# A change to a kernel

A Trainium2 kernel in raw Bass. Each change is traced through the code before it is run; then its result is given, and at the end why.

## The inputs

From the reference program:

~~~python
kernel_name = 'mk_gnn_preln_d4_gnn_r64_e9a030'
~~~

The reference program's inputs, by name, type and shape:

~~~text
x: float32 [100000, 128]
src: int32 [25000]
dst: int32 [25000]
edge_attr_128: float32 [25000, 128]
edge_attr_2: float32 [25000, 2]
L0_gnn_W_gea: float32 [128, 128]
L0_gnn_W_lin: float32 [128, 128]
L0_gnn_gamma: float32 [128]
L0_gnn_beta: float32 [128]
L1_gnn_W_lin: float32 [128, 128]
L1_gnn_att: float32 [4, 32]
L1_gnn_W_eb: float32 [4, 1]
L1_gnn_bias: float32 [128]
L1_gnn_W_res: float32 [128, 128]
L2_gnn_W: float32 [128, 384]
L3_gnn_W_l: float32 [128, 128]
L3_gnn_W_r: float32 [128, 128]
L3_gnn_b_l: float32 [128]
~~~

## The kernel

This version passes the check below. Parts that the changes do not touch are left out, as marked.

~~~python
import concourse.bass as bass
from concourse import mybir
from contextlib import ExitStack, contextmanager
f32 = mybir.dt.float32
bf16 = mybir.dt.bfloat16
i32 = mybir.dt.int32
ALU = mybir.AluOpType
ACT = mybir.ActivationFunctionType
AX = mybir.AxisListType
P = 125
J = 8
B = P * J
C = 128
H = 4
HC = C // H
# ... lines 16 to 19 left out
SLOPE = 0.2
NST = 4
NH = 3
START = 64
FIRST = 16
FAR = 1e30
# ... lines 26 to 63 left out
def gnn_program(nc, x, src_pt, dst_pt, run_last, run_last_before, run_end_before, dst_next_pt, src_row, dst_row, dst_prev_row,
                edge_attr, edge_attr2_pt, w_gea, w_lin0, w_lin0_t, gamma, beta, w_lin1, att, w_eb, bias1, w_res1,
                w_self2, w_fwd2, w_bwd2, w_l3, w_r3, b_l3, out):
    N, E = x.shape[0], edge_attr.shape[0]
    NB, EIT, T = N // B, E // B, E // P
    assert NB * B == N and EIT * B == E and NB == 4 * EIT
    CW = C + 1
    PE_, DV, AC, GP, SP_ = nc.tensor, nc.vector, nc.scalar, nc.gpsimd, nc.sync
    def dram(name, shape, dt=f32):
        return nc.dram_tensor(name, shape, dt, kind="Internal").ap()
    slot_of = dram("slot_of", [N, 1], i32)
# ... lines 75 to 78 left out
    apart_row = dram("apart_row", [1, E])
# ... lines 80 to 98 left out
        sem = nc.alloc_semaphore(name)
# ... lines 100 to 103 left out
    def sem_of(ctx, name):
        return ctx.enter_context(cleared_semaphore(name))
    def dma_sem(ctx, name):
        sem = sem_of(ctx, name)
# ... lines 108 to 111 left out
        for sem in primed:
# ... lines 113 to 117 left out
        for n, sem in enumerate(fresh):
# ... lines 119 to 125 left out
    def keep(name, shape, dt=f32):
        return top.enter_context(nc.sbuf_tensor(name, shape, dt))
# ... lines 128 to 138 left out
    src_i = keep("src_i", [P, T], i32)
    dst_i = keep("dst_i", [P, T], i32)
    R = J + 1
# ... lines 142 to 156 left out
    with ExitStack() as ctx:
        def tile(name, shape, dt=f32):
            return ctx.enter_context(nc.sbuf_tensor(name, shape, dt))
# ... lines 160 to 171 left out
        after, after_col = tile("after", [1, EIT + 1]), tile("after_col", [EIT, 1])
# ... lines 173 to 234 left out
            def step(ins):
                n[0] += 1
                ins.then_inc(dve, 1)
                v.wait_ge(dve, START + n[0])
# ... lines 239 to 289 left out
    def pipeline(eng, period, steps, count=EIT, tail=0):
        steps = sorted(((s // period, s % period, r, what) for s, r, what in steps), key=lambda t: t[1:3])
        first, last = min(t[0] for t in steps), max(t[0] for t in steps)
        def peeled(n):
            for back, _, _, what in steps:
                if 0 <= n - back < count:
                    what(eng, n - back)
        for n in range(first, last):
            peeled(n)
        end = max(last, count + first - tail)
        if end > last:
            with eng.Fori(last, end) as i:
                for back, _, _, what in steps:
                    what(eng, i - back if back else i)
        for n in range(end, count + last):
            peeled(n)
    class Stage:
        def __init__(self, ctx, tag, units, when=None, period=None, gram_bank=None, banks=4):
# ... lines 308 to 467 left out
    class Tick:
# ... lines 469 to 487 left out
        def place(self, stage, at, before=None, back=1):
# ... lines 489 to 516 left out
        def load(self, sp, i):
# ... lines 518 to 526 left out
        def moves(self, at={}):
            s = self.stage
            steps = [(s.when[self.k[0]] + 3 - s.period, 0, self.load)]
            last = at.get("store", (s.when[self.k[3]] + 3, 0))
            return steps + ([(*last, self.store)] if self.s_stored is not None else [])
    def wait_sw(pool, sem, value):
        pool.wait_ge(sem, value)
        pool.sem_inc(pool_passed, 1)
    def wait_sp(sp, sem, value):
        sp.wait_ge(sem, value)
        sp.sem_inc(sp_passed, 1)
    def gather(to, table, index):
        return GP.indirect_dma_start(out=to, out_offset=None, in_=table,
                                     in_offset=bass.IndirectOffsetOnAxis(ap=index, axis=0))
    def scatter(table, index, of, limit):
        return GP.indirect_dma_start(out=table, out_offset=bass.IndirectOffsetOnAxis(ap=index, axis=0), in_=of,
                                     in_offset=None, bounds_check=limit, oob_is_err=False)
# ... lines 544 to 547 left out
    def bcast_row(t, i, n):
        return t[:, bass.ds(i * B, B)].to_broadcast([n, B])
    class Chain:
        def __init__(self, sem, steps):
            self.sem, self.steps, self.n, self.i, self.eng = sem, steps, 0, None, None
        def start(self, eng, i):
            assert self.n in (0, self.steps), self.n
            self.eng, self.i, self.n = eng, i, 0
            return self.step
        def step(self, ins):
            self.n += 1
            assert self.n <= self.steps
            ins.then_inc(self.sem, 1)
            self.eng.wait_ge(self.sem, self.i * self.steps + (self.n + START))
        def passed(self, eng, i):
            eng.wait_ge(self.sem, i * self.steps + (self.steps + START))
    NAMED = HALF
    class Runs:
        def __init__(self, ctx, tag, V, width, drow, s_row, carry_bank, banks, stored=None):
# ... lines 567 to 585 left out
        def load(self, sp, i):
# ... lines 587 to 594 left out
        def take_rows(self, v, i):
# ... lines 596 to 599 left out
        def equalities(self, v, i):
# ... lines 601 to 650 left out
    with ExitStack() as ctx:
# ... lines 652 to 655 left out
        t_bank, c_bank = (ctx.enter_context(nc.psum_tensor("A_" + n, [128, 512], f32)) for n in ("T", "carry"))
# ... lines 657 to 667 left out
        st = Stage(ctx, "A", [uU, grams[0], uV, *grams[1:]], gram_bank=gram_bank, banks=3)
        pl = st.plan
        gate = tile("gate", [P, J, C])
        V = tile("V", [P, J, 2 * C])
        junk = tile("junk", [P, J, P])
        upper = tile("upper", [P, P])
        drow, srow = tile("drow", [P, B], i32), tile("srow", [P, B], i32)
# ... lines 675 to 684 left out
        src8, dst8 = tile("src8", [P, J], i32), tile("dst8", [P, J], i32)
        once8, slot8 = tile("once8", [P, NAMED], i32), tile("slot8", [P, NAMED], i32)
        s_upper, s_set = sem_of(ctx, "A_upper_set"), sem_of(ctx, "A_constants_set")
        s_gl, s_dr, s_sr = sem_of(ctx, "A_gate_loaded"), sem_of(ctx, "A_dst_row"), sem_of(ctx, "A_src_row")
# ... lines 689 to 692 left out
        runs = Runs(ctx, "A", V, 2 * C, drow, s_dr, c_bank[:, 0:2 * C], [t_bank], stored=s_eqst)
# ... lines 694 to 698 left out
        s_cols, s_map = sem_of(ctx, "A_source_columns"), dma_sem(ctx, "A_slot_named")
# ... lines 700 to 704 left out
        def _(pool):
# ... lines 706 to 727 left out
            def fetch_targets(pool, i):
                pool.wait_ge(s_v, FIRST + i * (16 * J))
                GP.tensor_copy(dst8[:, :], dst_i[:, bass.ds(i * J, J)]).then_inc(s_cols2, 1)
# ... lines 731 to 733 left out
                for j in range(J):
                    gather(xv[:, j, :], x[:, :], dst8[:, j:j + 1]).then_inc(s_v, 16)
# ... lines 736 to 738 left out
            pool.wait_ge(s_map, FIRST + 16 * NAMED * EIT)
        @block.sync
        def _(sp):
# ... lines 742 to 754 left out
            def load_targets(sp, i):
                wait_sp(sp, runs.s_eq, START + i)
                sp.dma_start(drow[:, :], bcast_row(dst_row, i, P)).then_inc(s_dr, 16)
            def load_sources(sp, i):
                wait_sp(sp, s_cnt, START + i)
                sp.dma_start(srow[:, :], bcast_row(src_row, i, P)).then_inc(s_sr, 16)
# ... lines 761 to 787 left out
        def _(v):
# ... lines 789 to 796 left out
            def repeats(v, i):
# ... lines 798 to 808 left out
                DV.scalar_tensor_tensor(out=once_i[:, bass.ds(i * J, J)], in0=again[:, bass.ds(i * J, J)],
                                        scalar=float(N), in1=s8[:, :], op0=ALU.mult, op1=ALU.add).then_inc(s_once, 1)
            def add_h(v, i, k, to, x_, s_stored):
                v.wait_ge(s_stored, START + i * 32)
                v.wait_ge(st.s_norm, START + i * (2 * pl.n) + 2 * k + 2)
                DV.tensor_tensor(to[:, :, :], x_[:, :, :], st.h[k % NH][:, :, 0:C], ALU.add).then_inc(st.s_xh, 1)
            def add_u(v, i):
                add_h(v, i, kU, a0b["S"], xu, s_sta["S"])
            def end_u(v, i):
                v.wait_ge(s_gate, START + i + 1)
                for half in range(2):
                    ps = st.part(v, i, kU, half, 1)
                    sl = slice(half * HALF, half * HALF + HALF)
                    DV.tensor_tensor(V[:, sl, C:2 * C], ps, V[:, sl, 0:C], ALU.mult).then_inc(st.s_done["D"], 1)
# ... lines 823 to 833 left out
            def finish(v, i):
# ... lines 835 to 841 left out
                DV.tensor_tensor(hh[:, :, :], agg[:, :, :], yb["D"][:, :, :], ALU.add).then_inc(s_ag, 1)
# ... lines 843 to 851 left out
        def _(a):
            a.wait_ge(s_set, START + 1)
            def gates(a, i):
                a.wait_ge(s_gl, START + i * 32 + 32)
                runs.used(a, i)
                AC.activation(V[:, :, 0:C], gate[:, :, :], ACT.Sigmoid).then_inc(s_gate, 1)
# ... lines 858 to 864 left out
            def squares(a, i):
# ... lines 866 to 868 left out
                AC.activation(sq_y[:, :, :], yb["D"][:, :, :], ACT.Square).then_inc(s_sq, 1)
            def keep_sums(g):
                def do(a, i):
# ... lines 872 to 877 left out
                    AC.activation(to[:, :, C:2 * C], bank[:, :, C:2 * C], ACT.Copy).then_inc(runs.s_total, 1)
# ... lines 879 to 901 left out
    with ExitStack() as ctx:
# ... lines 903 to 910 left out
        step_ = sem_of(ctx, "N_dve_step")
# ... lines 912 to 926 left out
        def _(a):
            a.wait_ge(step_, START + VAR_STEP)
            AC.activation(col[:, 5:6], col[:, 4:5], ACT.Sqrt, bias=col[:, 11:12]).then_inc(s_std, 1)
# ... lines 930 to 934 left out
        def _(v):
            n = [0]
            def step(ins):
                n[0] += 1
                ins.then_inc(step_, 1)
                v.wait_ge(step_, START + n[0])
# ... lines 941 to 972 left out
    with ExitStack() as ctx:
# ... lines 974 to 976 left out
        tick = Tick(x0, final, s_x0, None, 0)
        st = Stage(ctx, "W", tick.units, period=5)
# ... lines 979 to 993 left out
    with ExitStack() as ctx:
        tile = lambda n, s, d=f32: ctx.enter_context(nc.sbuf_tensor("B_" + n, s, d))
        sem = lambda n: sem_of(ctx, "B_" + n)
# ... lines 997 to 1007 left out
        bn_step = {k: Chain(sem("bn_step_" + k), 2) for k in "DS"}
# ... lines 1009 to 1011 left out
        s_cols, s_map = sem("source_columns"), dma_sem(ctx, "B_source_named")
        s_lcols, s_lmap = sem("lead_columns"), dma_sem(ctx, "B_lead_named")
        tick = Tick(x0, final, s_x0, s_fin, 3)
# ... lines 1015 to 1021 left out
        st = Stage(ctx, "B", [uS, t3, t2, t1, uT, t0, uD])
        kS, kT, kD = 0, 4, 6
        tick.place(st, (1, 2, 3, 5))
# ... lines 1025 to 1028 left out
        def _(pool):
            prime(pool)
            LATE = J - NAMED
            def name_sources(pool, i):
                pool.wait_ge(s_map, FIRST + i * (16 * LATE))
                GP.tensor_copy(lead8[:, 0:LATE], once_i[:, bass.ds(i * J + NAMED, LATE)]).then_inc(s_cols, 1)
                GP.tensor_copy(slot8[:, 0:LATE], slot_v[:, bass.ds(i * J + NAMED, LATE)]).then_inc(s_cols, 1)
                wait_sw(pool, s_cols, START + i * 2 + 2)
                for n in range(LATE):
                    wait_sw(pool, s_map, FIRST + i * (16 * LATE) + 16 * n)
                    scatter(slot_of[:, :], lead8[:, n:n + 1], slot8[:, n:n + 1], N - 1).then_inc(s_map, 16)
            pipeline(pool, 1, [(0, 0, name_sources)])
            pool.wait_ge(s_map, FIRST + 16 * LATE * EIT)
            def name_leads(pool, i):
                pool.wait_ge(s_lmap, FIRST + i * (16 * J))
                GP.tensor_copy(lead8[:, :], lead_i[:, bass.ds(i * J, J)]).then_inc(s_lcols, 1)
                GP.tensor_copy(slot8[:, :], slot_e[:, bass.ds(i * J, J)]).then_inc(s_lcols, 1)
                wait_sw(pool, s_lcols, START + i * 2 + 2)
                for j in range(J):
                    scatter(slot_of[:, :], lead8[:, j:j + 1], slot8[:, j:j + 1], N - 1).then_inc(s_lmap, 16)
            pipeline(pool, 1, [(0, 0, name_leads)])
            pool.wait_ge(s_lmap, FIRST + 16 * T)
        @block.sync
        def _(sp):
            def load(k, unit):
# ... lines 1054 to 1072 left out
            n = st.period
            pipeline(sp, n, tick.moves() + [(kS + 3 - n, 1, load("S", kS)), (kD + 3 - n, 1, load("D", kD)),
# ... lines 1075 to 1079 left out
        def _(v):
            def start(k):
                def do(v, i):
                    step = bn_step[k].start(v, i)
                    v.wait_ge(s_in[k], START + i * 64 + 64)
                    mul = bn_mul[:, :].unsqueeze(1).to_broadcast([P, J, C])
                    add = bn_add[:, :].unsqueeze(1).to_broadcast([P, J, C])
                    step(DV.tensor_tensor(yb[k][:, :, :], yb[k][:, :, :], mul, ALU.mult))
                    step(DV.tensor_tensor(yb[k][:, :, :], yb[k][:, :, :], add, ALU.add))
                    DV.scalar_tensor_tensor(out=a0b[k][:, :, :], in0=yb[k][:, :, :], scalar=0.0, in1=a0b[k][:, :, :],
                                            op0=ALU.max, op1=ALU.add).then_inc(s_x1[k], 1)
                return do
            def end(k, unit, to, s_stored):
                def do(v, i):
                    v.wait_ge(s_stored, START + i * 32)
                    for half in range(2):
                        ps = st.part(v, i, unit, half, 1)
                        DV.tensor_tensor(halves(to, half), ps, halves(a0b[k], half), ALU.add)\
                            .then_inc(st.s_done["D"], 1)
                return do
            pipeline(v, st.period, st.vector({kS: end("S", kS, x2s, s_xst), kD: end("D", kD, res, s_rst), **tick.ends()},
                                           {("end", 0): (3, 0.5), ("stats", 1): (0, 1.5), ("stats", 2): (2, 2.5),
                                            ("stats", 6): (6, 2.5)})
                     + [(kS - 1, 3, start("S")), (kD - 1, 3, start("D"))])
        @block.scalar
        def _(a):
            def proj(k, unit):
                def do(a, i):
                    a.wait_ge(s_pst[k], START + i * 32)
                    st.copy_part(a, i, unit, 0, pj[k])
                return do
            def second(a, i):
                for half in range(2):
                    for q in range(3):
                        if half == 0:
                            a.wait_ge(s_2st[q], START + i * 32)
                        bank = st.part(a, i, kT, half, q)
                        AC.activation(halves(part2[q], half), bank, ACT.Copy).then_inc(st.s_done["A"], 1)
            pipeline(a, st.period, st.scalar({kS: proj("S", kS), kD: proj("D", kD), kT: second}, {("std", 1): (1, 1.5)}))
        @block.tensor
        def _(pe):
            pipeline(pe, st.period, st.tensor())
    clear_semaphores()
    with ExitStack() as ctx:
        tile = lambda n, s, d=f32: ctx.enter_context(nc.sbuf_tensor("C_" + n, s, d))
        sem = lambda n: sem_of(ctx, "C_" + n)
        psum = lambda n, w=512: ctx.enter_context(nc.psum_tensor("C_" + n, [128, w], f32))
# ... lines 1127 to 1139 stand in the diff
        ones_h = tile("ones_h", [H, P])
        att_b, eb_b = tile("att_b", [P, C]), tile("eb_b", [P, H])
        lg, ls, ew, mf = (tile(n, [P, J, H]) for n in ("lg", "ls", "ew", "mf"))
        red8 = tile("red8", [P, J])
        JH = J * H
        arg, ex = tile("arg", [P, 3 * JH + H]), tile("ex", [P, 3 * JH + H])
        den, gd, ed = (tile(n, [P, J, H]) for n in ("den", "gd", "ed"))
        resb, x2b = tile("resb", [P, J, C]), tile("x2b", [P, J, C])
        part2 = [tile(f"part2{n}", [P, J, C]) for n in range(3)]
        src8, pu8 = tile("src8", [P, J], i32), tile("pu8", [P, J], i32)
        ss8, sd8 = tile("ss8", [P, J], i32), tile("sd8", [P, J], i32)
        t_bank, r_bank = psum("T"), psum("R")
        l_bank = psum("L")
# ... lines 1153 to 1164 stand in the diff
                  ready=lambda v, i: v.wait_ge(s_x2, START + i + 1))
        st = Stage(ctx, "C", tick.units + [uD], period=6, when=[0, 1, 2, 3, 5], banks=3)
# ... lines 1167 to 1223 stand in the diff
            def store_x2(sp, i):
                wait_sp(sp, s_x2, START + i + 1)
                split_load(sp, own(x2t["D"], i), x2b, s_xst)
            def store_parts(sp, i):
# ... lines 1228 to 1234 stand in the diff
        @block.vector
        def _(v):
            runs.clear()
            DV.memset(ones_h[:, :], 1.0)
            DV.memset(apart[:, B:B + 1], -FAR)
            DV.memset(f_last[:, :], -FAR).then_inc(s_set, 1)
            v.wait_ge(s_set, START + 1)
            v.wait_ge(s_con, START + 16)
            v.wait_ge(s_con2, START + 16)
            heads = lambda t: t.rearrange("p j (h c) -> p j h c", c=HC)
            spread = lambda t: t.unsqueeze(3).to_broadcast([P, J, H, HC])
            a_row = att_b[:, :].unsqueeze(1).to_broadcast([P, J, C])
            e_row = eb_b[:, :].unsqueeze(1).to_broadcast([P, J, H])
            part = lambda t, n: t[:, n * JH:(n + 1) * JH].rearrange("p (j h) -> p j h", h=H)
# ... lines 1249 to 1258 stand in the diff
                step(DV.tensor_tensor(z[:, :, :], z[:, :, :], a_row, ALU.mult))
                step(DV.tensor_reduce(lg[:, :, :], heads(z[:, :, :]), AX.X, ALU.add))
# ... lines 1261 to 1284 stand in the diff
                DV.tensor_copy(f_last[:, :], F[:, B - 1:B])
                DV.tensor_scalar(f_diag[:, :], ident[0:H, 0:H], f_diff[:, 0:1], None, ALU.mult).then_inc(s_G, 1)
            def exponents(v, i):
                step = ch["exponents"].start(v, i)
                v.wait_ge(s_lg, START + i + 1)
                v.wait_ge(s_ls, START + i + 1)
                v.wait_ge(s_R, START + i + 1)
                m = part(r_bank[0:P, :], 0)
                step(DV.tensor_tensor(mf[:, :, :], m, ls[:, :, :], ALU.max))
                DV.tensor_tensor(part(arg, 0), lg[:, :, :], m, ALU.subtract)
                DV.tensor_tensor(part(arg, 1), m, mf[:, :, :], ALU.subtract)
                DV.tensor_tensor(part(arg, 2), ls[:, :, :], mf[:, :, :], ALU.subtract)
                DV.tensor_scalar(arg[:, 3 * JH:], r_bank[0:P, JH:JH + H], 0.0, None, ALU.min).then_inc(s_arg, 1)
            def values(v, i):
                v.wait_ge(s_ex, START + i + 1)
                DV.tensor_tensor(heads(V[:, :, 0:C]), heads(pu[:, :, :]), spread(part(ex, 0)), ALU.mult)
                DV.tensor_copy(V[:, :, C:CH], part(ex, 0))
                f, kept = ex[0:R, 3 * JH:3 * JH + H], runs.kept
                DV.tensor_tensor(kept[:, C:CH], kept[:, C:CH], f, ALU.mult)
                before = kept[:, 0:C].rearrange("p (h c) -> p h c", c=HC)
                DV.tensor_tensor(before, before, f.unsqueeze(2).to_broadcast([R, H, HC]), ALU.mult).then_inc(s_V, 1)
            def finish(v, i):
                step = ch["finish"].start(v, i)
                g, es, total = part(ex, 1), part(ex, 2), runs.total[:, :, C:CH]
                runs.ready(v, i)
                step(DV.tensor_tensor(den[:, :, :], total, g, ALU.mult))
                step(DV.tensor_tensor(den[:, :, :], den[:, :, :], es, ALU.add))
                step(DV.tensor_scalar(den[:, :, :], den[:, :, :], 1e-12, None, ALU.max))
# ... lines 1313 to 1335 stand in the diff
                    AC.activation(lgT[:, n * (B // 2):(n + 1) * (B // 2)], l_bank[0:H, 0:B // 2], ACT.Copy)\
                        .then_inc(s_lgT, 1)
                return do
            def exponentials(a, i):
                a.wait_ge(s_arg, START + i + 1)
                AC.activation(ex[:, :], arg[:, :], ACT.Exp).then_inc(s_ex, 1)
            def second(a, i):
                for half in range(2):
                    for q in range(3):
                        if half == 0:
                            a.wait_ge(s_2st[q], START + i * 32)
                        bank = st.part(a, i, kD, half, q)
                        AC.activation(halves(part2[q], half), bank, ACT.Copy).then_inc(st.s_done["A"], 1)
            def keep_first(a, i):
# ... lines 1350 to 1356 stand in the diff
        def _(pe):
            pe.wait_ge(s_set, START + 1)
            def turn_logits(half):
                def do(pe, i):
                    pe.wait_ge(s_lg, START + i + 1)
                    pe.wait_ge(s_lgT, START + i * 2 + half)
                    for j in range(HALF):
                        ins = PE_.transpose(l_bank[0:H, j * P:(j + 1) * P], lg[:, half * HALF + j, :], ident[0:P, 0:P])
                    ins.then_inc(s_lT, 1)
                return do
            def turn_maxima(pe, i):
                pe.wait_ge(s_G, START + i + 1)
                pe.sem_inc(pe_passed, 1)
                for j in range(J):
                    PE_.transpose(r_bank[0:P, j * H:(j + 1) * H], G[:, j * P:(j + 1) * P], ident[0:H, 0:H])
                PE_.matmul(r_bank[0:P, JH:JH + H], ones_h[:, :], f_diag[:, :], start=True, stop=True).then_inc(s_R, 1)
            def carry(pe, i):
                pe.wait_ge(s_V, START + i + 1)
                runs.carry(pe, i)
            pipeline(pe, st.period, st.tensor({("turn", 1): (3, -0.5)})
                     + [(-2, -1, turn_logits(0)), (-2, 0.5, turn_logits(1)), (1, -0.5, turn_maxima), (2, -1, carry), (2, 2, runs.sums(0)),
                        (3, -0.25, runs.sums(1)), (3, 2, runs.sums(2))])
    clear_semaphores()
    with ExitStack() as ctx:
        tile = lambda n, s, d=f32: ctx.enter_context(nc.sbuf_tensor("D_" + n, s, d))
        sem = lambda n: sem_of(ctx, "D_" + n)
        psum = lambda n: ctx.enter_context(nc.psum_tensor("D_" + n, [128, 512], f32))
# ... lines 1384 to 1387 left out
        drow, srow = tile("drow", [P, B], i32), tile("srow", [P, B], i32)
        s8, rc8 = tile("s8", [P, J], i32), tile("rc8", [P, J])
        idx, apart = tile("idx", [P, T], i32), tile("apart", [P, T])
        idx_lo, idx_hi = tile("idx_lo", [P, HALF], i32), tile("idx_hi", [P, HALF], i32)
        from8, to8 = tile("from8", [P, J], i32), tile("to8", [P, J], i32)
        selfb, meanb, sumb = tile("selfb", [P, J, C]), tile("meanb", [P, J, C]), tile("sumb", [P, J, C])
        GROUPS = [range(0, 2), range(2, 5), range(5, 8)]
        t_bank, b_bank = psum("T"), [psum(f"B{n}") for n in range(len(GROUPS))]
# ... lines 1396 to 1399 left out
        s_dr, s_sr, s_sl, s_eq = sem("dst_row"), sem("src_row"), sem("self_loaded"), sem("equalities_ready")
        s_B, s_Bs = sem("back_in_psum"), sem("back_kept")
        runs = Runs(ctx, "D", fu, CW, drow, s_dr, b_bank[0][:, 2 * CW:3 * CW], [t_bank])
        s_idx, s_sum, s_sst = sem("back_index_step"), sem("self_plus_mean"), sem("stored_self")
        ticks = [Tick(x0[k], final[k], s_x0[k], s_fin[k], 3 + 2 * EIT + k, 2, f"_{k}") for k in range(2)]
        st = Stage(ctx, "D", ticks[0].units + ticks[1].units, when=[0, 1, 2, 3, 5, 6, 7, 8], period=10, banks=2)
# ... lines 1406 to 1408 left out
        ch = {n: Chain(sem("step_" + n), c) for n, c in (("source", 1), ("finish", 3))}
# ... lines 1410 to 1412 left out
        def _(pool):
            prime(pool)
            pool.wait_ge(s_set, START + 2)
            def add_back(pool, i, j, index):
                pool.wait_ge(s_add, i * (16 * J) + (16 * j + FIRST))
                pool.sem_inc(s_freed, 1)
                GP.indirect_dma_start(out=back[:, :], in_=bs[:, j, :], in_offset=None, compute_op=ALU.add,
                                      out_offset=bass.IndirectOffsetOnAxis(ap=index, axis=0)).then_inc(s_add, 16)
            def source_half(pool, i, fetches, adds):
                if fetches:
                    pool.wait_ge(s_fu, FIRST + i * (16 * J))
                    GP.tensor_copy(from8[:, :], slot_s[:, bass.ds(i * J, J)]).then_inc(s_from, 1)
                    wait_sw(pool, s_from, START + i + 1)
                    wait_sw(pool, runs.s_sum, START + i * runs.n)
                if adds:
                    GP.tensor_copy(idx_hi[:, :], idx[:, bass.ds(i * J + (HALF - 2 * J), HALF)]).then_inc(s_hi, 1)
                    wait_sw(pool, s_hi, i + (START - 1))
                for j in range(J):
                    if fetches:
                        gather(fu[:, j, 0:C], fwd2[:, :], from8[:, j:j + 1]).then_inc(s_fu, 16)
# ... lines 1433 to 1436 left out
            def target_half(pool, i, fetches, adds):
                if fetches:
                    pool.wait_ge(s_bv, FIRST + i * (16 * J))
                    GP.tensor_copy(to8[:, :], slot_d[:, bass.ds(i * J, J)]).then_inc(s_to, 1)
                    wait_sw(pool, s_to, START + i + 1)
                    wait_sw(pool, s_B, START + i * len(GROUPS))
                if adds:
                    GP.tensor_copy(idx_lo[:, :], idx[:, bass.ds(i * J - J, HALF)]).then_inc(s_lo, 1)
                    wait_sw(pool, s_lo, START + i)
                for j in range(J):
                    if fetches:
                        gather(bv[:, j, 0:C], bwd2[:, :], to8[:, j:j + 1]).then_inc(s_bv, 16)
# ... lines 1449 to 1455 left out
            with pool.Fori(2, EIT) as i:
# ... lines 1457 to 1461 left out
            pool.wait_ge(s_add, FIRST + 16 * T)
        @block.sync
        def _(sp):
            def load_indices(sp, i):
                wait_sp(sp, runs.s_eq, START + i)
                wait_sp(sp, s_eq, START + i)
                sp.dma_start(drow[:, :], bcast_row(dst_row, i, P)).then_inc(s_dr, 16)
                sp.dma_start(srow[:, :], bcast_row(src_row, i, P)).then_inc(s_sr, 16)
# ... lines 1470 to 1480 left out
        def _(v):
# ... lines 1482 to 1485 left out
            DV.tensor_tensor(apart[:, :], pads[:, 0:1].to_broadcast([P, T]), slot_s[:, :], ALU.subtract).then_inc(s_idx, 1)
            v.wait_ge(s_idx, START + 1)
            DV.tensor_tensor(apart[:, :], apart[:, :], again[:, :], ALU.mult).then_inc(s_idx, 1)
            v.wait_ge(s_idx, START + 2)
            DV.tensor_tensor(idx[:, :], apart[:, :], slot_s[:, :], ALU.add).then_inc(s_set, 1)
            def same_source(v, i):
# ... lines 1492 to 1495 left out
                DV.tensor_tensor(Q[:, :, :], by_tile(srow), to_rows(s8), ALU.is_equal).then_inc(s_eq, 1)
            def finish(v, i):
# ... lines 1498 to 1505 left out
                DV.tensor_tensor(sumb[:, :, :], meanb[:, :, :], selfb[:, :, :], ALU.add).then_inc(s_sum, 1)
# ... lines 1507 to 1526 left out
        def _(pe):
            pe.wait_ge(s_set, START + 1)
            def carry(pe, i):
                pe.wait_ge(s_fu, FIRST + i * (16 * J) + 16 * J)
                pe.wait_ge(s_Bs, i * len(GROUPS) + (1 - len(GROUPS) + START))
                runs.carry(pe, i)
            def backs(pe, i):
                pe.wait_ge(s_bv, FIRST + i * (16 * J) + 16 * J)
                pe.wait_ge(s_eq, START + i + 1)
# ... lines 1536 to 1543 left out
    with ExitStack() as ctx:
        tile = lambda n, s, d=f32: ctx.enter_context(nc.sbuf_tensor("E_" + n, s, d))
        sem = lambda n: sem_of(ctx, "E_" + n)
        x2b = {k: tile("x2" + k, [P, J, C]) for k in "DS"}
# ... lines 1548 to 1562 left out
        st = Stage(ctx, "E", units, when=[0, 2], period=4)
        kk = {"D": 0, "S": 1}
        pl = st.plan
        ch = {k: Chain(sem("dve_step_" + k), 4) for k in "DS"}
# ... lines 1567 to 1569 left out
        def _(pool):
            prime(pool)
            pool.wait_ge(s_idx, START + 2)
            def put(pool, i):
                pool.wait_ge(s_out, FIRST + i * (16 * J))
                GP.tensor_copy(put8[:, :], outs[:, bass.ds(i * J, J)]).then_inc(s_put, 1)
# ... lines 1576 to 1580 left out
            pool.wait_ge(s_out, FIRST + 16 * T)
        @block.sync
        def _(sp):
            def load(k, base):
# ... lines 1585 to 1603 left out
        def _(v):
            def start(k):
                def do(v, i):
                    step = ch[k].start(v, i)
                    v.wait_ge(s_in[k], START + i * 96 + 96)
                    step(DV.tensor_scalar(rc8[k][:, :], backb[k][:, :, C], 1.0, None, ALU.max))
                    step(DV.reciprocal(rc8[k][:, :], rc8[k][:, :]))
                    step(DV.tensor_tensor(backb[k][:, :, 0:C], backb[k][:, :, 0:C],
                                          rc8[k][:, :].unsqueeze(2).to_broadcast([P, J, C]), ALU.mult))
                    step(DV.tensor_tensor(selfb[k][:, :, :], selfb[k][:, :, :], backb[k][:, :, 0:C], ALU.add))
                    n = kk[k]
                    v.wait_ge(st.s_norm, i * (2 * pl.n) + (2 * n + 2 - 2 * pl.n + START))
                    v.wait_ge(st.s_done["D"], i * pl.by["D"] + pl.taken("D", n, 1, 1, back=1))
                    DV.scalar_tensor_tensor(out=x3b[k][:, :, :], in0=selfb[k][:, :, :], scalar=0.0, in1=x2b[k][:, :, :],
                                            op0=ALU.max, op1=ALU.add).then_inc(s_x3[k], 1)
                return do
            def end(k):
                def do(v, i):
# ... lines 1622 to 1624 left out
                    else:
                        v.wait_ge(s_out, FIRST + i * (16 * J))
# ... lines 1627 to 1631 left out
            DV.tensor_tensor(far[:, :], slot_s[:, :], slot_v[:, :], ALU.not_equal).then_inc(s_idx, 1)
            v.wait_ge(s_idx, START + 1)
            DV.scalar_tensor_tensor(out=outs[:, :], in0=far[:, :], scalar=float(N), in1=src_i[:, :],
                                    op0=ALU.mult, op1=ALU.add).then_inc(s_idx, 1)
# ... lines 1636 to 1647 left out
    with ExitStack() as ctx:
        tile = lambda n, s, d=f32: ctx.enter_context(nc.sbuf_tensor("F_" + n, s, d))
        sem = lambda n: sem_of(ctx, "F_" + n)
        pu = tile("pu", [P, J, CW])
        drow = tile("drow", [P, B], i32)
# ... lines 1653 to 1656 left out
        c_bank = ctx.enter_context(nc.psum_tensor("F_carry", [128, 512], f32))
        s_pu, s_out = dma_sem(ctx, "F_src_rows"), dma_sem(ctx, "F_rows_written")
        s_set, s_from, s_lead, s_dr, s_ld = (sem(n) for n in (
            "constants_set", "slots_copied", "leads_copied", "dst_row", "x4_D_loaded"))
        s_res = sem("rows_ready")
        runs = Runs(ctx, "F", pu, CW, drow, s_dr, c_bank[:, 0:CW], t_banks)
        ch = {n: Chain(sem("step_" + n), c) for n, c in (("finish", 3),)}
# ... lines 1664 to 1666 left out
        def _(pool):
            prime(pool)
            pool.wait_ge(s_set, START + 1)
            def fetch(pool, i):
                runs.used(pool, i)
                pool.wait_ge(s_pu, FIRST + i * (16 * J))
                GP.tensor_copy(from8[:, :], slot_s[:, bass.ds(i * J, J)]).then_inc(s_from, 1)
                wait_sw(pool, s_from, START + i + 1)
                for j in range(J):
                    gather(pu[:, j, 0:C], proj3[:, :], from8[:, j:j + 1]).then_inc(s_pu, 16)
            def put(pool, i):
                pool.wait_ge(s_out, FIRST + i * (16 * J))
                GP.tensor_copy(lead8[:, :], lead_i[:, bass.ds(i * J, J)]).then_inc(s_lead, 1)
# ... lines 1680 to 1684 left out
            pool.wait_ge(s_out, FIRST + 16 * T)
        @block.sync
        def _(sp):
            with sp.Fori(0, EIT) as i:
                wait_sp(sp, runs.s_eq, START + i)
                sp.dma_start(drow[:, :], bcast_row(dst_row, i, P)).then_inc(s_dr, 16)
# ... lines 1691 to 1693 left out
        def _(v):
            runs.clear()
            DV.memset(pu[:, :, C:CW], 1.0).then_inc(s_set, 1)
            v.wait_ge(s_set, START + 1)
            def finish(v, i):
# ... lines 1699 to 1705 left out
                v.wait_ge(s_out, FIRST + i * (16 * J))
                DV.tensor_tensor(outb[:, :, :], meanb[:, :, :], x4d[:, :, :], ALU.add).then_inc(s_res, 1)
# ... lines 1708 to 1716 left out
        def _(pe):
            pe.wait_ge(s_set, START + 1)
            def add_up(pe, i):
                pe.wait_ge(s_pu, FIRST + i * (16 * J) + 16 * J)
# ... lines 1721 to 1745 left out
    before = np.concatenate([none, ends[:-1, J - 1]])[None, :]
# ... lines 1747 to 1765 left out
~~~

## The check

Each version is built for the chip and then run in the instruction-level simulator with its race detector on. The run must end, and the outputs must be finite and agree with the reference within bounds. A version can fail by a data race, a semaphore race, a deadlock, NaN or inf, wrong values, a read of memory that it has not written, or a refusal by the build. The simulator fills memory that was never written with NaN and refuses most reads of bytes that still belong to an earlier tile.

## Change 1, to the kernel above

~~~diff
--- before.py
+++ after.py
@@ -1127,13 +1127,11 @@
         x0, final = tile("x0", [P, J, C]), tile("final", [P, J, C])
         s_x0, s_fin = sem("x_block"), sem("out_stored")
         pu, pv = tile("pu", [P, J, C]), tile("pv", [P, J, C])
-        pv_kept = tile("pv_kept", [P, J, C])
-        z, mixed = tile("z", [P, J, C]), tile("mixed", [P, J, C])
+        pv_kept = tile("pv_kept", [P, 2 * J, C])
+        z, zs, zf, mixed = (tile(n, [P, J, C]) for n in ("z", "zs", "zf", "mixed"))
         CH = C + H
         V = tile("V", [P, J, CH])
-        drow = tile("drow", [P, B], i32)
-        drow4, dprev = tile("drow4", [H, B], i32), tile("dprev", [H, B], i32)
-        s_seg, s_dr4 = sem("segments_ready"), sem("segment_rows")
+        s_apart = sem("boundaries_loaded")
         apart = tile("apart", [H, B + 1])
         lgT, F, G = tile("lgT", [H, B]), tile("F", [H, B]), tile("G", [H, B])
         f_last, f_diff, f_diag = tile("f_last", [H, 1]), tile("f_diff", [H, 1]), tile("f_diag", [H, H])
@@ -1153,12 +1151,12 @@
         s_con, s_con2, s_set = sem("att_loaded"), sem("eb_loaded"), sem("constants_set")
         s_pu, s_pv, s_slots = (dma_sem(ctx, "C_" + n) for n in ("src_rows", "dst_rows", "slots_fetched"))
         s_cols, s_src, s_tgt = sem("slots_copied"), sem("sources_copied"), sem("targets_copied")
-        s_dr, s_rl = sem("index_rows"), sem("res_loaded")
+        s_dr, s_rl = sem("equalities_loaded"), sem("res_loaded")
         s_lg, s_ls, s_kept = sem("logits_ready"), sem("self_logits_ready"), sem("pv_kept")
         s_lT, s_lgT, s_G, s_R = sem("logits_turned"), sem("logits_row_ready"), sem("maximum_ready"), sem("maximum_turned")
         s_arg, s_ex, s_V = sem("exponents_ready"), sem("exp_ready"), sem("values_ready")
         s_x2 = sem("x2_ready")
-        runs = Runs(ctx, "C", V, CH, drow, s_dr, r_bank[:, 64:64 + CH], [t_bank])
+        runs = Runs(ctx, "C", V, CH, None, s_dr, r_bank[:, 64:64 + CH], [t_bank])
         s_xst, s_2st = sem("stored_x2"), [sem(f"stored_part2{n}") for n in range(3)]
         tick = Tick(x0, final, s_x0, s_fin, 3 + EIT)
         uD = Unit("D2", x2b, [("self2", None, "A"), ("fwd2", None, "A"), ("bwd2", None, "A")],
@@ -1167,57 +1165,48 @@
         kD = 4
         tick.place(st, range(4))
         pl = st.plan
-        ch = {n: Chain(sem("step_" + n), c) for n, c in (("logits", 4), ("self", 3), ("segments", 1), ("maxima", 3),
+        ch = {n: Chain(sem("step_" + n), c) for n, c in (("logits", 4), ("self", 3), ("maxima", 3),
                                                          ("exponents", 1), ("finish", 7))}
         start_semaphores()
         block = ctx.enter_context(nc.Block())
+        def kept_rows(i):
+            return pv_kept[:, bass.ds((i % 2) * J, J), :]
         @block.gpsimd
         def _(pool):
             prime(pool)
-            def find_slots(j):
-                gather(ss8[:, j:j + 1], slot_of[:, :], src8[:, j:j + 1]).then_inc(s_slots, 16)
-            def fetch(i, more):
+            def target_rows(pool, i):
                 pool.wait_ge(s_pv, FIRST + i * (16 * J))
                 GP.tensor_copy(sd8[:, :], slot_d[:, bass.ds(i * J, J)]).then_inc(s_tgt, 1)
                 pool.wait_ge(s_kept, START + i)
-                pool.wait_ge(s_lg, START + i)
                 wait_sw(pool, s_tgt, START + i + 1)
                 for j in range(J):
                     gather(pv[:, j, :], proj1[:, :], sd8[:, j:j + 1]).then_inc(s_pv, 16)
+            def take_slots(pool, i):
                 pool.wait_ge(s_slots, FIRST + i * (16 * J) + 16 * J)
                 pool.wait_ge(s_pu, FIRST + i * (16 * J))
-                if more:
-                    GP.tensor_copy(src8[:, :], src_i[:, bass.ds(i * J + J, J)]).then_inc(s_src, 1)
                 GP.tensor_copy(pu8[:, :], ss8[:, :]).then_inc(s_cols, 1)
                 GP.tensor_copy(slot_s[:, bass.ds(i * J, J)], ss8[:, :]).then_inc(s_cols, 1)
-                if more:
-                    pool.wait_ge(s_src, START + i + 2)
-                wait_sw(pool, s_cols, START + i * 2 + 2)
-                if more:
-                    for j in range(J):
-                        find_slots(j)
+            def find_slots(pool, i):
+                pool.wait_ge(s_slots, FIRST + i * (16 * J))
+                GP.tensor_copy(src8[:, :], src_i[:, bass.ds(i * J, J)]).then_inc(s_src, 1)
+                pool.wait_ge(s_cols, START + i * 2)
+                wait_sw(pool, s_src, START + i + 1)
+                for j in range(J):
+                    gather(ss8[:, j:j + 1], slot_of[:, :], src8[:, j:j + 1]).then_inc(s_slots, 16)
+            def source_rows(pool, i):
+                pool.wait_ge(s_cols, START + i * 2 + 2)
                 wait_sw(pool, s_V, START + i)
                 for j in range(J):
                     gather(pu[:, j, :], proj1[:, :], pu8[:, j:j + 1]).then_inc(s_pu, 16)
-            GP.tensor_copy(src8[:, :], src_i[:, 0:J]).then_inc(s_src, 1)
-            wait_sw(pool, s_src, START + 1)
-            for j in range(J):
-                find_slots(j)
-            with pool.Fori(0, EIT - 1) as i:
-                fetch(i, True)
-            fetch(EIT - 1, False)
+            pipeline(pool, 1, [(0, 0, target_rows), (0, 0.1, take_slots), (-1, 0.2, find_slots), (0, 0.3, source_rows)])
             pool.wait_ge(s_cols, START + 2 * EIT)
         @block.sync
         def _(sp):
             sp.dma_start(att_b[:, :], att.to_broadcast([P, C])).then_inc(s_con, 16)
             sp.dma_start(eb_b[:, :], w_eb.to_broadcast([P, H])).then_inc(s_con2, 16)
-            def load_targets(sp, i):
-                wait_sp(sp, runs.s_eq, START + i)
-                sp.dma_start(drow[:, :], bcast_row(dst_row, i, P)).then_inc(s_dr, 16)
-            def load_segments(sp, i):
-                wait_sp(sp, s_seg, START + i)
-                sp.dma_start(drow4[:, :], bcast_row(dst_row, i, H)).then_inc(s_dr4, 16)
-                sp.dma_start(dprev[:, :], bcast_row(dst_prev_row, i, H)).then_inc(s_dr4, 16)
+            def load_boundaries(sp, i):
+                wait_sp(sp, s_G, START + i)
+                sp.dma_start(apart[:, 0:B], bcast_row(apart_row, i, H)).then_inc(s_apart, 16)
             def load_res(sp, i):
                 wait_sp(sp, s_x2, START + i)
                 split_load(sp, resb, own(res1, i), s_rl)
@@ -1228,7 +1217,7 @@
                 for q, to in enumerate((own(self2["D"], i), rows(fwd2, i), rows(bwd2, i))):
                     wait_sp(sp, st.s_done["A"], i * pl.by["A"] + pl.taken("A", kD, 1, q))
                     split_load(sp, to, part2[q], s_2st[q])
-            pipeline(sp, st.period, tick.moves() + [(1 - 6, 1, load_targets), (-7, 1, load_segments), (-1, 1.5, load_res), (1, 1.5, store_x2),
+            pipeline(sp, st.period, tick.moves() + [(1 - 6, 1, runs.load), (-7, 1, load_boundaries), (-1, 1.5, load_res), (1, 1.5, store_x2),
                                                     (8, 3, store_parts)])
             for s_ in (s_fin, s_xst, *s_2st):
                 sp.wait_ge(s_, START + 32 * EIT)
@@ -1249,10 +1238,9 @@
             def logits(v, i):
                 step = ch["logits"].start(v, i)
                 v.wait_ge(s_ls, START + i + 1)
-                v.wait_ge(s_pv, FIRST + i * (16 * J) + 16 * J)
                 v.wait_ge(s_pu, FIRST + i * (16 * J) + 16 * J)
                 DV.tensor_copy(red8[:, :], reduced[:, bass.ds(i * J, J)])
-                step(DV.tensor_tensor(z[:, :, :], pu[:, :, :], pv[:, :, :], ALU.add))
+                step(DV.tensor_tensor(z[:, :, :], pu[:, :, :], kept_rows(i), ALU.add))
                 step(DV.scalar_tensor_tensor(out=z[:, :, :], in0=z[:, :, :], scalar=SLOPE, in1=z[:, :, :],
                                              op0=ALU.mult, op1=ALU.max))
                 DV.tensor_tensor(ew[:, :, :], red8[:, :].unsqueeze(2).to_broadcast([P, J, H]), e_row, ALU.mult)
@@ -1261,24 +1249,18 @@
                 DV.tensor_tensor(lg[:, :, :], lg[:, :, :], ew[:, :, :], ALU.add).then_inc(s_lg, 1)
             def self_logits(v, i):
                 step = ch["self"].start(v, i)
-                v.wait_ge(s_pv, FIRST + i * (16 * J) + 16 * J)
+                v.wait_ge(s_kept, START + i + 1)
                 v.wait_ge(s_arg, START + i)
-                v.wait_ge(s_lg, START + i)
-                step(DV.scalar_tensor_tensor(out=z[:, :, :], in0=pv[:, :, :], scalar=SLOPE, in1=pv[:, :, :],
+                step(DV.scalar_tensor_tensor(out=zs[:, :, :], in0=kept_rows(i), scalar=SLOPE, in1=kept_rows(i),
                                              op0=ALU.mult, op1=ALU.max))
-                step(DV.tensor_tensor(z[:, :, :], z[:, :, :], a_row, ALU.mult))
-                step(DV.tensor_reduce(ls[:, :, :], heads(z[:, :, :]), AX.X, ALU.add))
+                step(DV.tensor_tensor(zs[:, :, :], zs[:, :, :], a_row, ALU.mult))
+                step(DV.tensor_reduce(ls[:, :, :], heads(zs[:, :, :]), AX.X, ALU.add))
                 DV.scalar_tensor_tensor(out=ls[:, :, :], in0=ls[:, :, :], scalar=2.0, in1=e_row,
                                         op0=ALU.mult, op1=ALU.add).then_inc(s_ls, 1)
-            def segments(v, i):
-                step = ch["segments"].start(v, i)
-                v.wait_ge(s_dr4, START + i * 32 + 32)
-                step(DV.tensor_tensor(apart[:, 0:B], drow4[:, :], dprev[:, :], ALU.not_equal))
-                DV.tensor_scalar(apart[:, 0:B], apart[:, 0:B], -FAR, None, ALU.mult).then_inc(s_seg, 1)
-                v.wait_ge(s_seg, START + i + 1)
             def maxima(v, i):
                 step = ch["maxima"].start(v, i)
                 v.wait_ge(s_lgT, START + i * 2 + 2)
+                v.wait_ge(s_apart, START + i * 16 + 16)
                 step(DV.tensor_tensor_scan(F[:, :], apart[:, 0:B], lgT[:, :], f_last[:, 0:1], ALU.add, ALU.max))
                 step(DV.tensor_tensor_scan(G[:, ::-1], apart[:, B:0:-1], F[:, ::-1], -FAR, ALU.add, ALU.max))
                 step(DV.tensor_tensor(f_diff[:, :], f_last[:, :], G[:, 0:1], ALU.subtract))
@@ -1313,23 +1295,22 @@
                 step(DV.reciprocal(den[:, :, :], den[:, :, :]))
                 DV.tensor_tensor(gd[:, :, :], den[:, :, :], g, ALU.mult)
                 step(DV.tensor_tensor(ed[:, :, :], den[:, :, :], es, ALU.mult))
-                v.wait_ge(s_kept, START + i + 1)
                 DV.tensor_tensor(heads(mixed[:, :, :]), heads(runs.total[:, :, 0:C]), spread(gd[:, :, :]), ALU.mult)
-                step(DV.tensor_tensor(heads(z[:, :, :]), heads(pv_kept[:, :, :]), spread(ed[:, :, :]), ALU.mult))
+                step(DV.tensor_tensor(heads(zf[:, :, :]), heads(kept_rows(i)), spread(ed[:, :, :]), ALU.mult))
                 v.wait_ge(s_rl, START + i * 32 + 32)
-                step(DV.tensor_tensor(z[:, :, :], z[:, :, :], resb[:, :, :], ALU.add))
+                step(DV.tensor_tensor(zf[:, :, :], zf[:, :, :], resb[:, :, :], ALU.add))
                 v.wait_ge(s_xst, START + i * 32)
                 v.wait_ge(st.s_norm, i * (2 * pl.n) + (2 * kD + 2 - 2 * pl.n + START))
-                DV.tensor_tensor(x2b[:, :, :], mixed[:, :, :], z[:, :, :], ALU.add).then_inc(s_x2, 1)
+                DV.tensor_tensor(x2b[:, :, :], mixed[:, :, :], zf[:, :, :], ALU.add).then_inc(s_x2, 1)
             pipeline(v, st.period, st.vector(tick.ends(), {("stats", 2): (2, -0.5), ("end", 2): (4, 3.5), ("coef", 3): (3, 2.5), ("end", 3): (6, 0.5)})
-                     + [(-4, 3, self_logits), (-3, 3, logits), (-1, 3, segments), (-1, 4, maxima), (0, 3, exponents),
-                        (1, 3, values), (1, 4, runs.equalities), (4, 3, finish)])
+                     + [(-4, 3, self_logits), (-3, 3, logits), (-1, 4, maxima), (0, 3, exponents),
+                        (1, 3, values), (1, 4, runs.take_rows), (4, 3, finish)])
         @block.scalar
         def _(a):
             def keep_pv(a, i):
                 a.wait_ge(s_pv, FIRST + i * (16 * J) + 16 * J)
-                a.wait_ge(s_x2, START + i)
-                AC.activation(pv_kept[:, :, :], pv[:, :, :], ACT.Copy).then_inc(s_kept, 1)
+                a.wait_ge(s_x2, i + (START - 1))
+                AC.activation(kept_rows(i), pv[:, :, :], ACT.Copy).then_inc(s_kept, 1)
             def logit_rows(n):
                 def do(a, i):
                     a.wait_ge(s_lT, START + i * 2 + n + 1)
@@ -1350,7 +1331,7 @@
                 a.wait_ge(s_x2, START + i)
                 runs.keep_sums(0)(a, i)
             pipeline(a, st.period, st.scalar(at={("turned", 2): (3, 3), ("turned", 3): (4, 4.5), ("turned", 4): (6, 2.5)})
-                     + [(7, 2.5, second), (-2, 1.5, logit_rows(0)), (-2, 4, logit_rows(1)), (-2, 5, keep_pv), (1, 0.5, exponentials),
+                     + [(7, 2.5, second), (-2, 1.5, logit_rows(0)), (-2, 4, logit_rows(1)), (-4, 1.5, keep_pv), (1, 0.5, exponentials),
                         (2, 1.5, runs.keep_carry), (2, 4, keep_first),
                         (3, 1.5, runs.keep_sums(1)), (3, 4, runs.keep_sums(2))])
         @block.tensor
~~~

### Trace

1. Hunks, in the diff's order.
- Tiles: `pv_kept` grows to `[P, 2 * J, C]`. `zs` and `zf` are added. `drow`, `drow4`, `dprev`, `s_seg` and `s_dr4` go, and `s_apart` comes.
- `Runs` receives `None` for `drow`, and `s_dr` is renamed "equalities_loaded".
- The "segments" chain goes, and `kept_rows(i)` selects half `i % 2`.
- Pool: `fetch` is split into `target_rows`, `take_slots`, `find_slots` and `source_rows`.
- SP: `load_boundaries` writes `apart[:, 0:B]` from `apart_row`, and `runs.load` replaces `load_targets`.
- Vector: `logits` and `self_logits` read `kept_rows(i)`, `segments` goes, and `maxima` waits `s_apart`. `finish` uses `zf`, and `runs.take_rows` replaces `runs.equalities`.
- Scalar: `keep_pv` moves to (-4, 1.5) and waits `s_x2` at `i + (START - 1)`.

2. Space and shapes. One `[P, J, C]` f32 tile is 4096 bytes per partition. The additions are 4096 for the second half, 4096 for `zs` and 4096 for `zf`, 12288 in all. The removals are three rows of 1000 int32, 12000 bytes. Visible growth is 288 bytes. Whether `Runs` allocates more with `None` is in lines left out. `kept_rows` yields `[P, 8, 128]` at row 0 or 8, inside 16 rows, and it feeds ScalarE and VectorE operands in SBUF, which are legal.

3. Pool trips. With period 1 the backs are 0, 0, -1, 0, so `first` is -1 and `last` is 0. Peeled n=-1 runs `find_slots(0)`. The loop covers 0..EIT-2 with `find_slots(i+1)`, and the last peel n=EIT-1 skips `find_slots(EIT)`. Every block gets each step once, in the old order except that the `src8` copy follows the slot copies.

4. Can the slot gathers overwrite `ss8` or `src8` too soon? `find_slots(1)` waits `s_slots` at 16+128, so gathers of block 0 have landed and `src8` is free. `pool.wait_ge(s_cols, START + i * 2)` asks 66, meaning both copies out of `ss8` are complete. The new `src8` is covered by `wait_sw(pool, s_src, START + i + 1)`, asking 66 after two increments. For block 0 the values are 16, 64 and 65, all reachable. Pool cores are not mutually ordered, per the Trainium skill's GPSIMD page, and these are completion waits, so that case is handled.

5. `pu8` and `pu`. `take_slots(i)` waits `s_pu` at 16+128i, so the gathers of block i-1 have finished reading `pu8`. `source_rows(i)` waits `s_cols` at 66+2i for the new indices and `s_V` at 64+i for `values(i-1)`, the last reader of `pu`. `logits(i-1)` precedes it with chained waits. Eight gathers share one semaphore, but only the full 128 of a block is waited for and the next block starts after it, so no partial count misleads.

6. `pv`. Its only printed reader is now `keep_pv`, which waits `s_pv` at 16+128i+128. `target_rows(i)` waits `s_kept` at 64+i, so copy i-1 is complete. Dropping the `s_lg` wait loses nothing, because `logits` no longer touches `pv`.

7. Does the half-buffer of `pv_kept` get overwritten while in use? `keep_pv(2)` waits `s_x2` at 65, that is `finish(0)` complete. `finish(0)` is the last reader of half 0, and `logits(0)` and `self_logits(0)` precede it on the vector engine. For i=0 the wait is 63 and for i=1 it is 64, both already met and both on untouched halves. At the last trip, `keep_pv(EIT-1)` needs `finish(EIT-3)`. The readers: `self_logits(i)` waits `s_kept` at 65+i. `logits(i)` and `finish(i)` run later on that engine, so their removed waits are implied.

8. Scratch after the removed waits. `z` is private to `logits`, and its last reader, the reduce, is chained. `zs` is the same in `self_logits`. `zf` and `mixed` are read by the unchained `x2b` add of block i-1. `finish(i)` calls `runs.ready`, which by its name awaits the totals, and `keep_first` waits `s_x2` at 64+i before producing the first total. The body of `ready` is left out.

9. Question: did the removed `v.wait_ge(s_lg, START + i)` guard `ew` and `lg`? `self_logits(i)` still waits `s_arg` at 64+i. `exponents(i-1)` had waited `s_lg` at 64+i and `s_R`, and `s_R` follows the transposes through `s_lT`, `s_lgT` and `s_G`. Both tiles are free.

10. `f_last` is written by an unchained `tensor_copy` in `maxima(i-1)` and read as a scalar pointer in `maxima(i)`. The Trainium skill's vector page says a same-engine read after write needs a semaphore. The later `f_diag` increments `s_G`. `load_boundaries(i)` waits `s_G` at 64+i, and `maxima(i)` waits that load at 64+16i+16. `exponents(i-1)` gives a second path through `s_R`. The order survives the loss of the `s_seg` wait.

11. `apart`. The load writes columns 0..999, while column 1000 keeps its `-FAR` memset, ordered by `s_set`. The reload waits `s_G`, hence both scans, whose steps are chained. There is one load in flight and 16 per block, which the DMA page's counting rule allows. The producer of `apart_row` is left out, so its values (expected 0 or -1e30) cannot be traced.

12. Deadlock on SP? (-7,1) gives back -2 and slot 5: in iteration n, `load_boundaries(n+2)` waits for `maxima(n+1)`, at slot (5,4) of the same iteration. Behind it SP holds `load_res(n+1)` at (5,1.5), needed by `finish(n+1)` in the next iteration. The printed moves fall in slots 0 to 3, before or in the next trip. Trip n=-2 loads block 0 with wait 64; trip n=-1 loads block 1 after `maxima(0)`, which needs only block 0's load. No cycle appears.

13. Deadlock on ACT? `keep_pv(n+1)` stands at (2,1.5) of iteration n. It needs `finish(n-1)`, from slot 4 of iteration n-1, and `target_rows(n+1)`. The latter follows `source_rows(n)`, which needs `values(n-1)`, also earlier, and `keep_pv(n)`. None needs ACT work behind it. `self_logits(n+1)` at (2,3) follows, and `source_rows(n+1)` needs `values(n)` at (1,3), ahead of `logits(n+1)` at (3,3).

14. `runs.load` and `runs.take_rows`: both bodies are left out, so their counts on `s_dr` and `s_eq` cannot be checked. Phase A passes `stored=s_eqst`, which suggests that equalities are kept in DRAM. The load at (-5,1) is back -1 slot 1, and `take_rows` at (1,4) is back 0 slot 1, matching the old spacing of `load_targets` and `equalities`.

15. Weighing. Every printed exchange closes. The riskiest new access is the `keep_pv(i)` write into half `i % 2`, closed by `a.wait_ge(s_x2, i + (START - 1))`. The remaining risk lies in the unprinted `Runs` methods, the contents of `apart_row` and the lowering of `i % 2` inside a loop. The forecast is a pass.

Verdict before the run: it passes the check (chance of passing: 80 in 100).

### Result

The version passed the check.

## Why change 1 passed

A near version deadlocked:

~~~text
DeadlockException: Deadlock detected!
simulate(): machine quiescent with 7 timeline(s) still parked — deadlock:
  Core 0: ACT waits for PE, PE waits for DVE, DVE waits for ACT.
  The program has branches, so an instruction said to be still to come may never run.
  Core 0: ACT is stuck at I-6653 (Activation, kernel.py:1317): C_logits_turned (Sem120) is 64 and must be >= 65. PE I-7155 (Matmult, kernel.py:1345) would add 1, but comes 4 instructions after I-7151, where PE is stuck; 5 more instructions would add to it.
[cut]
~~~

From that version to this one:

~~~diff
--- before.py
+++ after.py
@@ -1332,5 +1332,5 @@
                 runs.keep_sums(0)(a, i)
             pipeline(a, st.period, st.scalar(at={("turned", 2): (3, 3), ("turned", 3): (4, 4.5), ("turned", 4): (6, 2.5)})
-                     + [(7, 2.5, second), (-2, 1.5, logit_rows(0)), (-2, 4, logit_rows(1)), (-2, 5, keep_pv), (1, 0.5, exponentials),
+                     + [(7, 2.5, second), (-2, 1.5, logit_rows(0)), (-2, 4, logit_rows(1)), (-4, 1.5, keep_pv), (1, 0.5, exponentials),
                         (2, 1.5, runs.keep_carry), (2, 4, keep_first),
                         (3, 1.5, runs.keep_sums(1)), (3, 4, runs.keep_sums(2))])
~~~

The easiest place to break is the position of `keep_pv` in ScalarE's program. `self_logits(i)` now waits `s_kept` at `START + i + 1`, so it needs `keep_pv(i)`, and `logits(i)` follows it on VectorE.

With period 6, `(-4, 1.5, keep_pv)` puts `keep_pv(n+1)` in iteration n at slot 2, before `logit_rows(0)` and `logit_rows(1)` of the same block at slot 4. The copy needs only the gathered rows and `finish` of two blocks earlier.

The near version had `(-2, 5, keep_pv)`: slot 4, behind both row copies. For block 0, ScalarE waited for the turned logits, `C_logits_turned` at 64 and needing 65. TensorE's `turn_logits(0)` likely waited `s_lg` for `logits(0)`, and VectorE likely waited `s_kept` in `self_logits(0)` for the copy ScalarE had not reached. The message names ACT, PE and DVE in that ring, but prints only ScalarE's semaphore.

The kernel before the change could keep the late slot: `self_logits` and `logits` read `pv` under `s_pv`, and on VectorE `s_kept` was awaited only in `finish`. The other wait on it, in the pool's `fetch(i)`, asked only for the copy of block i-1.

The deciding rule comes from the code and the message: each engine meets its waits in program order, so the producer must stand ahead of waits that depend on its result.

The trace in hindsight. The forecast was right. Step 13 decided it: `keep_pv(n+1)` at (2,1.5), `self_logits(n+1)` at (2,3), and no upstream need on later ScalarE work. It never named the return path through `logit_rows`, `turn_logits` and `logits`, which is what the near version ran into, and step 15 ranked the overwrite of a half of `pv_kept` above it.



Steps 8, 11 and 14 leaned on left-out lines: the body of `ready`, the contents of `apart_row`, and the `Runs` methods. The pass settles for the simulator that these are consistent, and that `i % 2` works inside the loop. It settles nothing about the chip.

To carry over. When a reader's wait is moved onto a copy made by another engine, find where that copy stands in its engine's program. Check that no wait ahead of it depends, through the other engines, on the reader.
